# Rescheduling of the mask staging, weight pieces, down-weight loads and the first feed-forward steps across the engines

A Trainium2 kernel in raw Bass, reviewed for correctness before it was run.

## The reference

~~~python
import numpy as np
import jax
import jax.numpy as jnp
def _softmax(x, axis=-1):
    return jax.nn.softmax(x, axis=axis)
def _gelu(x):
    return jax.nn.gelu(x, approximate=True)
def _silu(x):
    return jax.nn.silu(x)
def _sigmoid(x):
    return jax.nn.sigmoid(x)
def _layernorm(x, axis=-1, eps=1e-05):
    m = jnp.mean(x, axis=axis, keepdims=True)
    v = jnp.var(x, axis=axis, keepdims=True)
    return (x - m) / jnp.sqrt(v + eps)
def _scatter_add(tgt, idx, src, axis=0):
    return tgt.at[idx].add(src)
def _segment_sum(src, seg, n):
    return jax.ops.segment_sum(src, seg, n)
kernel_name = 'mk_flamingo_gated_d1_seqx_r4_38d104'
def setup_inputs(seed: int=0):
    np.random.seed(seed)
    _w = jnp.asarray
    def _rec_inputs():
        import jax
        import jax.numpy as jnp
        _rk = jax.random.key(seed)
        x = -0.000125 + 0.9999 * jax.random.normal(jax.random.fold_in(_rk, 1), (32, 128, 512), jnp.float32)
        _lenS = 128 - jax.random.randint(jax.random.fold_in(_rk, 7), (32,), 0, max(1, 128 // 4) + 1, jnp.int32)
        _lenS2 = 128 - jax.random.randint(jax.random.fold_in(_rk, 8), (32,), 0, max(1, 128 // 4) + 1, jnp.int32)
        _ctx_2048P = jax.random.normal(jax.random.fold_in(_rk, 11), (32, 16, 512), jnp.float32)
        _ctx_2048c = jax.random.dirichlet(jax.random.fold_in(_rk, 511), 0.3 * jnp.ones((16,), jnp.float32), (32, 128))
        _ctx_2048t = jnp.einsum('bsk,bkd->bsd', _ctx_2048c, _ctx_2048P)
        _ctx_2048t = _ctx_2048t * jax.lax.rsqrt(jnp.mean(jnp.square(_ctx_2048t)) + 1e-12) * 0.953939
        ctx_2048 = -0.000514642 + 1.00011 * (_ctx_2048t + 0.3 * jax.random.normal(jax.random.fold_in(_rk, 611), (32, 128, 512), jnp.float32))
        _validS = jnp.arange(128)[None, :] < _lenS[:, None]
        _validS2 = jnp.arange(128)[None, :] < _lenS2[:, None]
        _causal = jnp.tril(jnp.ones((128, 128), dtype=bool))
        mask_BxS2_bk0 = jnp.logical_not(jnp.broadcast_to(_validS2[:, :], (32, 128)))
        _g = jax.random.normal(jax.random.fold_in(_rk, 9001), (2, 1), jnp.float32)
        _g = jnp.sign(_g) * jnp.maximum(jnp.abs(_g), 1.0) + (_g == 0) * 1.0
        g_xattn = _g[0]
        g_ffn = _g[1]
        return (x, ctx_2048, mask_BxS2_bk0, g_xattn, g_ffn)
    x, ctx_2048, mask_BxS2_bk0, g_xattn, g_ffn = _rec_inputs()
    def _L0_xattn_setup():
        import jax, jax.numpy as jnp
        import numpy as np
        key = jax.random.key(seed)
        k1, k2, k3 = jax.random.split(key, 3)
        B, S, D, M = (8, 512, 512, 128)
        hidden_states = jax.random.normal(k1, (B, S, D), dtype=jnp.float32)
        memory_tokens = jax.random.normal(k2, (B, M, D), dtype=jnp.float32)
        memory_mask = jax.random.randint(k3, (B, M), 0, 2).astype(jnp.bool_)
        return {'hidden_states': hidden_states, 'memory_tokens': memory_tokens, 'memory_mask': memory_mask}
    _L0_xattn_all = _L0_xattn_setup()
    _L0_xattn_in = {k: v for k, v in _L0_xattn_all.items() if k in ()}
    del _L0_xattn_all
    def _L0_ffn_setup():
        import jax, jax.numpy as jnp
        import numpy as np
        def _sparsify_2to4(h):
            B, S, I = h.shape
            g = h.reshape(B, S, I // 4, 4)
            a = jnp.abs(g)
            _, idx = jax.lax.top_k(a, 2)
            pos = jnp.arange(4)
            mask = (pos == idx[..., 0:1]) | (pos == idx[..., 1:2])
            return (g * mask.astype(g.dtype)).reshape(B, S, I)
        key = jax.random.key(seed)
        k1, k2, k3, k4 = jax.random.split(key, 4)
        B, S, H, I = (4, 512, 512, 2048)
        x = jax.random.normal(k1, (B, S, H), dtype=jnp.float32)
        w_gate = jax.random.normal(k2, (H, I), dtype=jnp.float32) / np.sqrt(H)
        w_up = jax.random.normal(k3, (H, I), dtype=jnp.float32) / np.sqrt(H)
        w_down = jax.random.normal(k4, (I, H), dtype=jnp.float32) / np.sqrt(I)
        return {'x': x, 'w_gate': w_gate, 'w_up': w_up, 'w_down': w_down}
    _L0_ffn_all = _L0_ffn_setup()
    _L0_ffn_in = {k: v for k, v in _L0_ffn_all.items() if k in ('w_gate', 'w_up', 'w_down')}
    del _L0_ffn_all
    return {'x': x, 'ctx_2048': ctx_2048, 'mask_BxS2_bk0': mask_BxS2_bk0, 'g_xattn': g_xattn, 'g_ffn': g_ffn, 'L0_ffn_w_gate': _L0_ffn_in['w_gate'], 'L0_ffn_w_up': _L0_ffn_in['w_up'], 'L0_ffn_w_down': _L0_ffn_in['w_down']}
def reference(x, ctx_2048, mask_BxS2_bk0, g_xattn, g_ffn, L0_ffn_w_gate, L0_ffn_w_up, L0_ffn_w_down):
    import jax
    import jax.numpy as jnp
    def _L0_xattn_ref(hidden_states, memory_tokens, memory_mask):
        import jax, jax.numpy as jnp
        import numpy as np
        B, S, D = hidden_states.shape
        scale = 1.0 / jnp.sqrt(jnp.asarray(D, hidden_states.dtype))
        scores = jnp.einsum('bsd,bmd->bsm', hidden_states, memory_tokens) * scale
        neg_inf = jnp.asarray(-1e+30, scores.dtype)
        scores = jnp.where(memory_mask[:, None, :], scores, neg_inf)
        attn = jax.nn.softmax(scores, axis=-1)
        readout = jnp.einsum('bsm,bmd->bsd', attn, memory_tokens)
        valid_b = jnp.any(memory_mask, axis=-1)
        out = jnp.where(valid_b[:, None, None], readout, jnp.zeros_like(readout))
        return out
    def _L0_ffn_ref(x, w_gate, w_up, w_down):
        import jax, jax.numpy as jnp
        import numpy as np
        def _sparsify_2to4(h):
            B, S, I = h.shape
            g = h.reshape(B, S, I // 4, 4)
            a = jnp.abs(g)
            _, idx = jax.lax.top_k(a, 2)
            pos = jnp.arange(4)
            mask = (pos == idx[..., 0:1]) | (pos == idx[..., 1:2])
            return (g * mask.astype(g.dtype)).reshape(B, S, I)
        h = jax.nn.silu(jnp.einsum('bsh,hi->bsi', x, w_gate)) * jnp.einsum('bsh,hi->bsi', x, w_up)
        h_sparse = _sparsify_2to4(h)
        return jnp.einsum('bsi,ih->bsh', h_sparse, w_down)
    x = x + jnp.tanh(g_xattn[0]) * _L0_xattn_ref(_layernorm(x, axis=-1), ctx_2048, mask_BxS2_bk0)
    x = x + jnp.tanh(g_ffn[0]) * _L0_ffn_ref(_layernorm(x, axis=-1), L0_ffn_w_gate, L0_ffn_w_up, L0_ffn_w_down)
    return x
_drawn_inputs = setup_inputs
def setup_inputs(seed=0):
    import zlib
    import numpy as np
    out = dict(_drawn_inputs(seed))
    spreads = {}
    factors = {}
    for name, (base, spread) in spreads.items():
        noise = np.random.default_rng([zlib.crc32(name.encode()), seed]).standard_normal(out[name].shape)
        drawn = base * np.exp(spread * noise) if base else spread * noise
        out[name] = jnp.asarray(drawn.astype(out[name].dtype))
    for name, factor in factors.items():
        out[name] = (out[name] * factor).astype(out[name].dtype)
    return out
~~~

## The kernel before

This version passed the check below.

Parts that the change does not touch are left out, as marked.

~~~python
from contextlib import ExitStack
import concourse.bass as bass
from concourse import mybir
F32 = mybir.dt.float32
F32R = mybir.dt.float32r
BF16 = mybir.dt.bfloat16
U8 = mybir.dt.uint8
ALU = mybir.AluOpType
ACT = mybir.ActivationFunctionType
AX = mybir.AxisListType
P = 128
B, S, D = 32, 128, 512
M = 128
I = 2048
KC = D // P
GROUP = 4
QS = 4
IQ = I // QS
HALF = 512
TILES = HALF // P
PAIRS = B * S // (2 * HALF)
STEPS = PAIRS * QS
UNITS = 2 * STEPS
BUILT = 2 * QS
PROD = 7
EPS = 1e-5
SCALE = float(D) ** -0.5
BIG = 1e30
FEW = 0.9e30
LEAST = 1e-30
RING = 8
INPUTS = 9
LAG = 7
SLOTS = B + LAG
EARLY_AT = {33: ((0, 0), (0, 1)), 34: ((1, 0),), 35: ((1, 1),), 36: ((2, 0),), 37: ((2, 1),), 38: ((3, 0),)}
EARLY = [at for n in EARLY_AT for at in EARLY_AT[n]]
W_FROM = (0, 1, 0, 4, 2, 1, 3)
X_FROM = (0, 2, 3, 0, 1, 3, 2)
X_TO = (0, 1, 5, 3, 4, 2, 6)
X_AT = {m: i for i, m in enumerate(X_TO)}
CONVERT = {1: 0, 3: 1, 4: 2, 7: 3}
KEEP = {0: (2, ALU.is_ge, 2.0), 1: (0, ALU.is_ge, 1.0), 2: (1, ALU.is_le, 0.0), 3: (3, ALU.is_le, 1.0)}
PAIR = {(0, 1): 0, (2, 3): 1, (1, 3): 2, (0, 2): 3, (1, 2): 4, (0, 3): 5}
ORDER = (1, 0)
DIRECT = ((1, 1, 5), (1, 1, 6))
PIECE_AT = {6: (0, 2), 7: (0, 3), 11: (1, 0), 12: (1, 1), 28: (1, 2), 29: (1, 3), 36: (2, 0), 37: (2, 1)}
SPREAD_AT = {5: ((0, 0),), 6: ((0, 1),), 10: ((0, 2),), 11: ((0, 3),), 21: ((1, 0),), 22: ((1, 1),)}
SPREAD1_AT = {34: (1, 2), 35: (1, 3)}
SUM_AT = {12: (0, 0), 13: (0, 1), 14: (0, 2), 15: (0, 3)}
STORE0_AT = {30 + k: k for k in range(PROD)}
W0_AT = {7: 0, 8: 1, 15: 2, 16: 3, 17: 4, 18: 5, 19: 6}
X0_AT = ({22 + i: (0, i) for i in range(3)} | {25 + i: (1, i) for i in range(3)}
         | {29 + 2 * (i - 3) + k: (k, i) for i in range(3, 7) for k in range(2)})
X0_ORDER = [X0_AT[n] for n in sorted(X0_AT)]
IDLE_TURNS = (12, 10, 6)
X0_SUMS = [at for at in X0_ORDER if at[1] > 2]
def x_count(p, k, i):
    return X0_ORDER.index((k, i)) + 1 if p == 0 else 7 * (2 * p + k) + i + 1
def x_stores(m):
# ... lines 60 to 75 left out
RELOADED = [u for u in range(BUILT, UNITS) if u % BUILT]
LAST = STEPS - 1
LAST_ROWS = [(t, slice(0, D)) for t in range(TILES - 1)] + [(TILES - 1, slice(c, c + D // 2)) for c in (0, D // 2)]
DN_BUILT = [s for s in range(STEPS) if s < QS or s % QS]
# ... lines 80 to 82 left out
def flamingo_gated(nc, x, ctx, mask, g_xattn, g_ffn, w_gate, w_up, w_down, out):
    xnT_dram = nc.dram_tensor("xnT_scratch", [PAIRS - 1, P, KC, 2 * HALF], F32).ap()
    w_dram = nc.dram_tensor("w_scratch", [BUILT, PROD, P, 8 * P], F32).ap()
    xm_dram = nc.dram_tensor("xm_scratch", [PAIRS - 1, PROD, P, 2, 2, HALF], F32).ap()
# ... lines 87 to 90 left out
    with whole:
        ARENA = 212736
        arena = whole.enter_context(nc.sbuf_tensor("arena", [P, ARENA], U8))
# ... lines 94 to 105 left out
        def sem(name):
            return whole.enter_context(nc.semaphore(name))
# ... lines 108 to 126 left out
        x1 = sb("x1", [P, 4, D], F32, 4)
        x1nT = sb("x1nT", [P, 2, KC, HALF], F32, 4)
        neg_max = sb("neg_max", [P, RING], F32, 4)
        bn6 = sb("bn6", [P, 2, 2, 6], F32, 4)
        stats = sb("stats", [P, RING, 3, 2], F32, 4)
        base3 = sb("base3", [P, RING, 3], F32, 4)
        power3 = sb("power3", [P, RING, 3], F32, 4)
        exponent3 = sb("exponent3", [P, 3], F32, 4)
        neg_mean = sb("neg_mean", [P, RING], F32, 4)
        neg_mean_rstd = sb("neg_mean_rstd", [P, RING], F32, 4)
        least = sb("least", [P, 3], F32, 4)
        minus_one = sb("minus_one", [P, 1], F32, 4)
        xattn_gate = sb("xattn_gate", [P, 1], F32, 4)
        gates_in = sb("gates_in", [P, 2], F32, 4)
        ident = sb("ident", [P, P], F32, 4)
        x_blk1 = sb("x_blk1", [P, 4, HALF], F32, 4)
        mask_in = x1nT[:, 0, 0:2].rearrange("p c n -> p (c n)").bitcast(U8)
        GROUP_M = RING * M
        sb = Place(shared)
        cp = sb("cp", [P, 2, 2, HALF], F32, 4)
        hidden = sb("hidden", [P, 2, GROUP, HALF], F32, 4)
        beats = sb("beats", [P, 6, HALF], BF16, 2)
        part = sb("part", [P, 2, HALF], BF16, 2)
        at_hi = sb.at
        h_hi = sb("h_hi", [P, 2, GROUP, HALF], F32R, 4)
        h_lo = sb("h_lo", [P, 2, GROUP, HALF], F32R, 4)
        at_dn = sb.at
        dn = sb("dn", [P, 2, GROUP, D], F32R, 4)
        x_out = sb("x_out", [P, 2, 2, HALF], F32R, 4)
        y_out = sb("y_out", [P, 4, D], F32, 4)
        dn_raw = Place(at_dn + 4 * GROUP * D)("dn_raw", [P, GROUP, D], F32, 4)
        h_abs = Place(at_hi)("h_abs", [P, 2, GROUP, HALF], F32, 4)
        sb = Place(0)
        dn_last = sb("dn_last", [P, 2, GROUP, D], F32R, 4)
        rows = sb("rows", [P, TILES, D], F32, 4)
        ps_a = [whole.enter_context(nc.psum_tensor(f"ps_a{e}", [P, HALF], F32)) for e in range(2)]
        ps_c = [whole.enter_context(nc.psum_tensor(f"ps_c{e}", [P, HALF], F32)) for e in range(2)]
        ps_d = [whole.enter_context(nc.psum_tensor(f"ps_d{e}", [P, HALF], F32)) for e in range(2)]
        ps_y = [whole.enter_context(nc.psum_tensor(f"ps_y{e}", [P, D], F32)) for e in range(2)]
# ... lines 166 to 209 left out
        def raw_at(u, blk):
            n = 2 * u + blk // 2
            return (w_raw_loaded, n + 1) if n < 5 else (w_raw_later, n - 4)
        def load_w_piece(engine, instructions, u, blk):
            wait(engine, spread_done, 4 * u + blk - 1)
            view = (gate_view, up_view)[blk // 2]
# ... lines 216 to 225 left out
        def x_raw(p, k):
            return x_blk1 if (p, k) == (0, 1) else x_blk
        def load_x_blk(sp, p, k):
            wait(sp, x_lo_done, x_count(0, 0, 6) if (p, k) == (1, 0) else 7 * (2 * p + k))
            if k == 0:
# ... lines 231 to 234 left out
        def dn_low(engine, instructions, s):
            for j in range(GROUP):
                raw, high, low = dn_places(s, j)
                engine.wait_ge(dn_hi_done, GROUP * DN_BUILT.index(s) + j + 1)
                instructions.tensor_tensor(low, raw, high.bitcast(F32), ALU.subtract).then_inc(dn_lo_done, 1)
        def spread_ready(engine, u, blk):
# ... lines 241 to 245 left out
        def raw_part(u, blk):
            g = u % 2
            return w_raw[:, blk % 2].rearrange("p c (m j) -> p j c m", j=GROUP)[:, 2 * g:2 * g + 2]
        def spread(act, u, blk):
            spread_ready(act, u, blk)
            nc.scalar.activation(w_blk[:, blk], raw_part(u, blk), ACT.Copy).then_inc(spread_done, 1)
        def w_high(act, u, k):
# ... lines 253 to 259 left out
            nc.scalar.activation(w_ring[:, k, :, 0], w_blk[:, W_FROM[k]], ACT.Copy).then_inc(w_hi_done, 1)
        def w_low(engine, instructions, u, k):
            engine.wait_ge(w_hi_done, 7 * u + k + 1)
            instructions.tensor_tensor(w_ring[:, k, :, 1], w_blk[:, W_FROM[k]], w_ring[:, k, :, 0].bitcast(F32),
# ... lines 264 to 329 left out
        def _(sp):
# ... lines 331 to 349 left out
            def load_w(u, k):
# ... lines 351 to 353 left out
                sp.dma_start(w_ring[:, k].rearrange("p e h c m -> p (e h c m)").bitcast(F32), w_dram[weights_of(u), k]
                             ).then_inc(w_loaded[k], 16)
            def load_dn(s):
                sp.wait_ge(spread_done, 4 * BUILT)
                sp.wait_ge(dn_lo_done, GROUP * DN_BUILT.index(s))
                sp.dma_start(w_raw[:].rearrange("p a b n -> p (a b n)"), down_view[weights_of(2 * s) // 2]
                             ).then_inc(dn_raw_later, 16)
            def load_xm(p, k):
# ... lines 362 to 368 left out
                sp.dma_start(xm[:, k].rearrange("p h c n -> p (h c n)").bitcast(F32),
                             xm_dram[p - 1, k].rearrange("p h c n -> p (h c n)")).then_inc(xm_loaded[k], 16)
            def load_mask(m):
                at_m = slice(m * GROUP_M, (m + 1) * GROUP_M)
                sp.dma_start(mask_in[:, at_m], mask.rearrange("b m -> (b m)")[at_m].rearrange("(a n) -> a n", a=1)
                             .to_broadcast([P, GROUP_M])).then_inc(mask_loaded[m], 16)
            for b in range(INPUTS):
                load(b)
                if b == 2:
                    load_mask(0)
                if b == 4:
                    for n, g in enumerate((g_xattn, g_ffn)):
                        sp.dma_start(gates_in[:, n:n + 1], g.rearrange("(a n) -> a n", a=1)
                                     .to_broadcast([P, 1])).then_inc(gates_loaded, 16)
                if b in (4, 5):
                    load_mask(b - 3)
                if b in (6, 7):
                    load_w_piece(sp, nc.sync, 0, b - 6)
            load_mask(3)
            for n in range(SLOTS):
                if 0 <= n - 5 < B:
                    if n - 5 + INPUTS < B:
                        load(n - 5 + INPUTS)
                    sp.wait_ge(x1_done, n - 4)
                    sp.dma_start(out[n - 5], x1[:, (n - 5) % 4]).then_inc(x1_stored[(n - 5) % 4], 16)
                b = n - LAG
                if b >= 2 * TILES and b % TILES == TILES - 1:
                    h = b // TILES
                    sp.wait_ge(nT_copied, b + 1)
                    sp.dma_start(xnT_dram[h // 2 - 1, :, :, (h % 2) * HALF:(h % 2) * HALF + HALF], x1nT[:, h % 2]
                                 ).then_inc(xnT_stored[h % 2], 16)
                if n in PIECE_AT:
                    load_w_piece(sp, nc.sync, *PIECE_AT[n])
                if n in STORE0_AT:
                    store_w(0, STORE0_AT[n])
                if n == SLOTS - 3:
                    load_x_blk(sp, 1, 0)
            for k in range(6):
                store_w(1, k)
            x_stored_at(0, 0)
            store_w(1, 6)
            store_w(2, 0)
            store_w(2, 1)
            x_stored_at(0, 1)
            for k in range(2, 6):
                store_w(2, k)
            store_w(2, 6)
            for s in range(1, STEPS):
                p = s // QS
                for half in range(2):
                    u = 2 * s + half
                    built = u + 1 < BUILT
                    if built:
                        x_stored_at(s, 2 * half)
                        for k in range(4):
                            store_w(u + 1, k)
                        if half == 0:
                            x_stored_at(s, 1)
                        for k in range(4, PROD):
                            store_w(u + 1, k)
                        if half == 1:
                            x_stored_at(s, 3)
                    else:
                        for k in range(PROD):
                            if u + 1 in RELOADED:
                                load_w(u + 1, k)
                                if k == 3:
                                    x_stored_at(s, 2 * half)
                            elif u + 1 < UNITS:
                                if s >= QS and k == PROD - 1:
                                    x_stored_at(s, 2)
                                load_xm(p + 1, k)
                                if k == 3 and p in range(1, PAIRS - 2):
                                    load_x_blk(sp, p + 2, 0)
                        if u + 1 in RELOADED:
                            x_stored_at(s, 2 * half + 1)
                        if half == 1 and s >= QS and s in DN_BUILT and s != LAST:
                            load_dn(s)
                        if half == 0 and s == LAST:
                            load_dn(s)
                if s == QS - 1:
                    load_x_blk(sp, 2, 0)
            sp.wait_ge(made[2], 2 * UNITS)
            for t in range(TILES):
                n = TILES * (2 * LAST - 1) + t
                sp.wait_ge(y_stored[n % 4], 16 * (n // 4 + 1))
            b = B - RING + TILES * ORDER[1]
            sp.dma_start(rows[:], out.rearrange("b s d -> s b d")[:, b:b + TILES]).then_inc(rows_loaded, 16)
            for i, (t, columns) in enumerate(LAST_ROWS):
                sp.wait_ge(y_added, i + 1)
                sp.dma_start(out[b + t][:, columns], rows[:, t, columns]).then_inc(rows_stored, 16)
# ... lines 460 to 463 left out
        def _(pool):
# ... lines 465 to 476 left out
            for n in range(-1, SLOTS - 1):
# ... lines 478 to 498 left out
                if n in CONVERT:
# ... lines 500 to 502 left out
                    nc.gpsimd.tensor_scalar(mask_neg[:, part_m], mask_in[:, part_m], -BIG, BIG, ALU.mult,
                                            ALU.add).then_inc(mask_neg_done, 1)
                for u, blk in SPREAD_AT.get(n, ()):
                    spread_ready(pool, u, blk)
# ... lines 507 to 516 left out
            for h in range(2):
                pool.wait_ge(xnT_stored[h], 16 * (PAIRS - 1))
            def load_dn(s):
                wait(pool, y_done, 2 * TILES * s)
                wait(pool, dn_lo_done, GROUP * s)
                nc.gpsimd.dma_start(dn_raw[:].rearrange("p j n -> p (j n)"), down_view[s]).then_inc(dn_raw_loaded, 16)
            def add_y(n):
# ... lines 524 to 549 left out
        def _(act):
# ... lines 551 to 558 left out
            for n in range(SLOTS):
# ... lines 560 to 567 left out
                if 0 <= b < B:
                    act.wait_ge(neg_max_done, b + 1)
                    wait(act, pT_done, b - 1)
                    nc.scalar.activation(probs[:, b % 2], neg_scores[:, b % 2, 0:M], ACT.Exp, bias=neg_max[:, b % RING:b % RING + 1],
                                         scale=-1.0, accum_out=stats[:, (b + 4) % RING, 2, 1:2]).then_inc(probs_done, 1)
                b = n
                if b < B:
                    wait(act, xT_done, b - 1)
                    act.wait_ge(shift_done, b + 1)
                    nc.scalar.activation(xn[:, b % 2], x_in[:, b % INPUTS], ACT.Identity,
                                         bias=neg_mean_rstd[:, (b - 1) % RING:(b - 1) % RING + 1],
                                         scale=power3[:, (b - 1) % RING, 0:1]).then_inc(xn_done, 1)
                b = n - 7
                if 0 <= b < B:
                    h = b // TILES
                    act.wait_ge(nT_done, b + 1)
                    if b < 2 * TILES:
                        for k in range(2):
                            last = nc.scalar.activation(
                                x_raw(0, k)[:].rearrange("p (a h) n -> p a h n", a=2)[:, :, h, b % TILES * P:b % TILES * P + P],
                                ps_nT.rearrange("p (a k) n -> p a k n", a=2)[:, :, k], ACT.Copy)
                    else:
                        if b == 2 * TILES:
                            act.wait_ge(mask_neg_done, B // RING)
                        if b % TILES == 0:
                            wait(act, xnT_stored[h % 2], 16 * (h // 2 - 1))
                        last = nc.scalar.activation(x1nT[:, h % 2, :, (b % TILES) * P:(b % TILES) * P + P], ps_nT,
                                                    ACT.Copy)
                    last.then_inc(nT_copied, 1)
                b = n - 3
                if 0 <= b < B:
                    if b == 0:
                        act.wait_ge(gates_loaded, 32)
                        nc.scalar.activation(xattn_gate[:], gates_in[:, 0:1], ACT.Tanh).then_inc(gates_done, 1)
                        nc.scalar.activation(ffn_gate[:], gates_in[:, 1:2], ACT.Tanh).then_inc(gates_done, 1)
                    act.wait_ge(pT_done, b + 1)
                    wait(act, av_done, b - 1)
                    if b == 0:
                        act.wait_ge(gates_done, 1)
                    nc.scalar.activation(probsT[:, b % 2], ps_pT[:, 0:P], ACT.Identity,
                                         scale=xattn_gate[:]).then_inc(pT_copied, 1)
                if n in W0_AT:
                    w_high(act, 0, W0_AT[n])
                if n in X0_AT:
                    x_high(act, 0, *X0_AT[n])
                if n == B + 3:
                    act.wait_ge(av_done, B)
                    copy_a0(0, 0)
                    copy_a0(0, 1)
                if n in SPREAD1_AT:
                    spread(act, *SPREAD1_AT[n])
                if n == SLOTS - 2:
                    copy_a1(0, 0)
                    copy_a1(0, 1)
            def copy_d0(u, e):
                j, s = tile_of(u, e), u // 2
                act.wait_ge(made[3], 2 * u + e + 1)
                wait(act, h_lo_done, kept_count(s - 1, 0, j) if s > 0 else 0)
                nc.scalar.activation(hidden[:, 1, j], ps_d[e][:], ACT.Copy).then_inc(d0_copied[e], 1)
            def silu0(u, e):
                act.wait_ge(c11_done[e], u + 1)
                nc.scalar.activation(cp[:, e, 0], cp[:, e, 0], ACT.Silu).then_inc(silu0_done[e], 1)
            def silu1(u, e):
                act.wait_ge(c12_done[e], u + 1)
                nc.scalar.activation(cp[:, e, 1], cp[:, e, 1], ACT.Silu).then_inc(silu1_done[e], 1)
            def absolute(s, order, j):
                h = ORDER[order]
                if (s, order) == (LAST, 1):
                    act.wait_ge(x_lo_done, 14 * PAIRS)
                else:
# ... lines 638 to 640 left out
            def h_high(s, order, j):
                h = ORDER[order]
                if (s, order) == (LAST, 1):
                    act.wait_ge(y_done, 2 * TILES * LAST)
                act.wait_ge(kept_done, kept_count(s, order, j))
                nc.scalar.activation(h_hi[:, h, j], hidden[:, h, j], ACT.Copy).then_inc(h_hi_done, 1)
            def dn_high(s, j):
                raw, high, low = dn_places(s, j)
                at = DN_BUILT.index(s)
# ... lines 650 to 657 left out
                nc.scalar.activation(high, raw, ACT.Copy).then_inc(dn_hi_done, 1)
            def x_high_at(s, point):
                if (at := x_point(s, point)) is not None:
                    x_high(act, *at)
# ... lines 662 to 670 left out
            for s in range(STEPS):
# ... lines 672 to 677 left out
                if s > 0:
# ... lines 679 to 690 left out
                    if s == 1:
# ... lines 692 to 698 left out
                        silu0(u, 1)
                        x_high_at(s, 0)
                    else:
                        for j in tiles:
                            h_high(s - 1, 0, j)
                        silu0(u, 0)
                        silu0(u, 1)
                        copy_a1(u, 0)
                        copy_a1(u, 1)
                        x_high_at(s, 0)
                        copy_d0(u, 0)
                        copy_d0(u, 1)
                    if s > 1 and s - 1 in DN_BUILT:
                        for j in range(GROUP):
                            dn_high(s - 1, j)
                    if building:
                        w_high(act, u + 1, 0)
                        spread(act, u + 1, 2)
                        w_high(act, u + 1, 1)
                        spread(act, u + 1, 3)
                    if s <= QS:
                        copy_y(s - 1, 0, 0)
                    if s == 1:
                        copy_y(s - 1, 0, 1)
                    for j in tiles[:2]:
                        h_high(s - 1, 1, j)
                    silu1(u, 0)
                    silu1(u, 1)
                    for t in range(TILES):
                        if t > (1 if s == 1 else 0 if s <= QS else -1):
                            copy_y(s - 1, 0, t)
                    if building:
                        for k in (2, 3, 4):
                            w_high(act, u + 1, k)
                        copy_a0(u + 1, 0)
                        copy_a0(u + 1, 1)
                        for k in (5, 6):
                            w_high(act, u + 1, k)
                    if s >= QS:
                        x_high_at(s, 1)
                else:
                    w_high(act, 1, 0)
# ... lines 741 to 746 left out
                    w_high(act, 1, 3)
                    spread(act, 2, 0)
                    w_high(act, 1, 4)
                    w_high(act, 1, 5)
                    silu1(0, 0)
                    silu1(0, 1)
                    spread(act, 2, 1)
                    for k in range(4):
                        act.wait_ge(x1_stored[k], 16 * (B // 4))
                    for k in range(2):
                        act.wait_ge(xnT_stored[k], 16 * (PAIRS - 1))
                    x_high_at(0, 0)
                    w_high(act, 1, 6)
                    copy_a0(1, 0)
                    copy_a0(1, 1)
                    spread(act, 2, 2)
                    for j in first:
                        absolute(0, 0, j)
                    w_high(act, 2, 0)
                    silu0(1, 0)
                    silu0(1, 1)
                    w_high(act, 2, 1)
                    dn_high(0, 0)
                    dn_high(0, 1)
                    copy_a1(1, 0)
                    copy_a1(1, 1)
                    dn_high(0, 2)
                    dn_high(0, 3)
                    x_high_at(0, 1)
                    spread(act, 2, 3)
                    copy_d0(1, 0)
                    copy_d0(1, 1)
                    w_high(act, 2, 2)
                    w_high(act, 2, 3)
                    w_high(act, 2, 4)
                    silu1(1, 0)
                    silu1(1, 1)
                    w_high(act, 2, 5)
                    for j in second:
                        absolute(0, 0, j)
                    w_high(act, 2, 6)
                    continue
                u = 2 * s + 1
                building = u + 1 < BUILT
                if s < QS:
                    x_high_at(s, 1)
                else:
                    copy_a0(u, 0)
                    copy_a0(u, 1)
                for j in tiles[2:]:
                    h_high(s - 1, 1, j)
                if building:
                    spread(act, u + 1, 0)
                if s == 1:
                    copy_a1(u, 0)
# ... lines 802 to 846 left out
        def _(dve):
            def aggregate(n):
                b = n - 6
                if 0 <= b < B:
                    dve.wait_ge(bn2_done, b + 1)
                    nc.vector.bn_aggr(stats[:, n % RING, 1], bn6[:, 1, b % 2]).then_inc(stats2_done, 1)
            dve.wait_ge(stats_set, 1)
            for n in range(-2, SLOTS):
# ... lines 855 to 857 left out
                if 0 <= b < B:
                    dve.wait_ge(bn1_done, b + 1)
                    nc.vector.bn_aggr(stats[:, n % RING, 0], bn6[:, 0, b % 2]).then_inc(stats1_done, 1)
                b = n - 7
                if 0 <= b < B:
                    wait(dve, nT_done, b - 1)
                    dve.wait_ge(power_done, n + 1)
                    nc.vector.tensor_scalar(x1n[:, b % 2], x1[:, b % 4], stats[:, (n - 1) % RING, 1, 0:1],
                                            power3[:, (n - 1) % RING, 1:2], ALU.subtract, ALU.mult).then_inc(x1n_done, 1)
                if n >= B:
                    aggregate(n)
# ... lines 869 to 874 left out
                if 0 <= b < B:
                    wait(dve, probs_done, b - 1)
                    dve.wait_ge(scores_done, b + 1)
                    if b % RING == 0:
                        dve.wait_ge(mask_neg_done, b // RING + 1)
                    nc.vector.scalar_tensor_tensor(neg_scores[:, b % 2, 0:M], ps_sc[b % 2][:, 0:M], -SCALE,
                                                   mask_neg[:, b * M:b * M + M], ALU.mult, ALU.add).then_inc(neg_scores_done, 1)
# ... lines 882 to 906 left out
            def add_c11(u, e):
                dve.wait_ge(made[1], 2 * u + e + 1)
                dve.wait_ge(a0_copied[e], u + 1)
                nc.vector.tensor_tensor(cp[:, e, 0], ps_c[e][:], cp[:, e, 0], ALU.add).then_inc(c11_done[e], 1)
            def add_c22(u, e):
                j = tile_of(u, e)
                dve.wait_ge(made[4], 2 * u + e + 1)
                dve.wait_ge(d0_copied[e], u + 1)
                nc.vector.tensor_tensor(hidden[:, 1, j], ps_a[e][:], hidden[:, 1, j], ALU.add).then_inc(c22_done[e], 1)
            def add_c12(u, e):
                dve.wait_ge(made[5], 2 * u + e + 1)
                dve.wait_ge(a1_copied[e], u + 1)
                nc.vector.tensor_tensor(cp[:, e, 1], ps_d[e][:], cp[:, e, 1], ALU.add).then_inc(c12_done[e], 1)
            def gated0(u, e):
                j = tile_of(u, e)
                dve.wait_ge(made[6], 2 * u + e + 1)
                dve.wait_ge(silu0_done[e], u + 1)
                wait(dve, h_lo_done, kept_count(u // 2 - 1, 1, j) if u > 1 else 0)
                nc.vector.tensor_tensor(hidden[:, 0, j], ps_a[e][:], cp[:, e, 0], ALU.mult).then_inc(h0_done[e], 1)
            def gated1(u, e):
                j = tile_of(u, e)
                dve.wait_ge(silu1_done[e], u + 1)
                dve.wait_ge(c22_done[e], u + 1)
                nc.vector.tensor_tensor(hidden[:, 1, j], hidden[:, 1, j], cp[:, e, 1], ALU.mult).then_inc(h1_done[e], 1)
            def compare(s, order, pairs):
                hs = 2 * s + order
                h = ORDER[order]
                for i, j in pairs:
                    dve.wait_ge(abs_done, GROUP * hs + max(abs_place(s, order, i), abs_place(s, order, j)) + 1)
                    wait(dve, kept_done, GROUP * hs)
                    nc.vector.tensor_tensor(beats[:, PAIR[i, j]], abs_of(s, order)[:, i], abs_of(s, order)[:, j],
                                            ALU.is_ge).then_inc(beats_done, 1)
            REST = ((0, 2), (1, 2), (0, 3), (1, 3))
            def count_wins(s, order):
# ... lines 941 to 949 left out
                nc.vector.tensor_tensor(beats[:, 2:4], beats[:, 2:4],
                                        beats[:, PAIR[1, 2]:PAIR[1, 2] + 1].to_broadcast([P, 2, HALF]),
                                        ALU.add).then_inc(wins_done, 1)
            def keep(s, order, tiles):
                hs = 2 * s + order
                h = ORDER[order]
                dve.wait_ge(wins_done, hs + 1)
                for j in tiles:
                    at, test, bound = KEEP[j]
                    wins = (beats[:, 2], beats[:, 3], part[:, 0], part[:, 1])[at]
                    nc.vector.scalar_tensor_tensor(hidden[:, h, j], wins, bound, hidden[:, h, j], test,
                                                   ALU.mult).then_inc(kept_done, 1)
            def h_low(s, order, j):
                hs = 2 * s + order
                h = ORDER[order]
                dve.wait_ge(h_hi_done, kept_count(s, order, j))
                nc.vector.tensor_tensor(h_lo[:, h, j], hidden[:, h, j], h_hi[:, h, j].bitcast(F32),
                                        ALU.subtract).then_inc(h_lo_done, 1)
            def x_low_at(s, point):
                if (at := x_point(s, point)) is not None:
                    p, k, i = at
                    x_low(dve, nc.vector, p, k, i)
                    x_sum(dve, p, k, i + 1)
            for s in range(STEPS):
# ... lines 974 to 977 left out
                building = u + 1 < BUILT
                tiles = kept_order(s - 1)
                if s > 1:
                    add_c11(u, 0)
                    add_c11(u, 1)
                    for j in tiles:
                        h_low(s - 1, 0, j)
                    compare(s - 1, 1, first + second + REST[:2])
                    if s > QS:
                        x_low_at(s, 0)
                    add_c22(u, 0)
                    add_c22(u, 1)
                    if s <= QS:
                        dn_low(dve, nc.vector, s - 1)
                        x_low_at(s, 0)
                    compare(s - 1, 1, REST[2:])
                    if s > QS and s - 1 in DN_BUILT:
                        dn_low(dve, nc.vector, s - 1)
                    count_wins(s - 1, 1)
                    keep(s - 1, 1, tiles[:2])
                    add_c12(u, 0)
                    add_c12(u, 1)
                    for j in tiles[:2]:
                        h_low(s - 1, 1, j)
                elif s == 1:
                    for j in tiles:
                        h_low(0, 0, j)
                    w_low(dve, nc.vector, 2, 6)
                    add_c11(2, 0)
                    add_c11(2, 1)
                    add_c22(u, 0)
                    add_c22(u, 1)
                    compare(0, 1, first + second)
                    compare(0, 1, REST)
                    add_c12(u, 0)
                    add_c12(u, 1)
                    count_wins(0, 1)
                    keep(0, 1, tiles[:2])
                    for j in tiles[:2]:
                        h_low(0, 1, j)
                if s > 0:
                    gated0(u, 0)
                    gated1(u, 0)
                    gated0(u, 1)
                    gated1(u, 1)
                    if building:
                        w_low(dve, nc.vector, u + 1, 0)
                        w_low(dve, nc.vector, u + 1, 1)
                        for i in range(4):
                            w_sum(dve, u + 1, i)
                        for k in range(2, 4):
                            w_low(dve, nc.vector, u + 1, k)
                    if s == 1:
                        x_low_at(s, 0)
                    if s >= QS:
                        x_low_at(s, 1)
                else:
                    add_c11(0, 0)
                    add_c11(0, 1)
                    w_low(dve, nc.vector, 1, 0)
                    w_sum(dve, 1, 2)
                    w_low(dve, nc.vector, 1, 1)
                    w_sum(dve, 1, 3)
                    w_low(dve, nc.vector, 1, 2)
                    add_c22(0, 0)
                    add_c22(0, 1)
                    w_low(dve, nc.vector, 1, 3)
                    w_low(dve, nc.vector, 1, 4)
                    add_c12(0, 0)
                    add_c12(0, 1)
                    w_low(dve, nc.vector, 1, 5)
                    gated0(0, 0)
                    gated0(0, 1)
                    gated1(0, 0)
                    gated1(0, 1)
                    x_low_at(0, 0)
                    w_low(dve, nc.vector, 1, 6)
                    add_c11(1, 0)
                    add_c11(1, 1)
                    w_low(dve, nc.vector, 2, 0)
                    compare(0, 0, first)
                    w_low(dve, nc.vector, 2, 1)
                    dn_low(dve, nc.vector, 0)
                    x_low_at(0, 1)
                    w_sum(dve, 2, 0)
                    w_sum(dve, 2, 1)
                    add_c22(1, 0)
                    add_c22(1, 1)
                    w_sum(dve, 2, 2)
                    w_sum(dve, 2, 3)
                    w_low(dve, nc.vector, 2, 2)
                    w_low(dve, nc.vector, 2, 3)
                    add_c12(1, 0)
                    gated0(1, 0)
                    add_c12(1, 1)
                    gated0(1, 1)
                    w_low(dve, nc.vector, 2, 4)
                    gated1(1, 0)
                    gated1(1, 1)
                    w_low(dve, nc.vector, 2, 5)
                    compare(0, 0, REST + second)
                    count_wins(0, 0)
                    keep(0, 0, kept_order(0))
                    continue
                u = 2 * s + 1
                building = u + 1 < BUILT
                keep(s - 1, 1, tiles[2:])
                add_c11(u, 0)
                add_c11(u, 1)
                if s < QS:
                    x_low_at(s, 1)
                if u < BUILT:
                    for k in range(4, PROD):
                        w_low(dve, nc.vector, u, k)
                for j in tiles[2:]:
                    h_low(s - 1, 1, j)
                compare(s, 0, first)
                x_low_at(s, 2)
                add_c22(u, 0)
                add_c22(u, 1)
                add_c12(u, 0)
                add_c12(u, 1)
                gated0(u, 0)
                gated1(u, 0)
# ... lines 1102 to 1141 left out
        def _(pe):
# ... lines 1143 to 1247 left out
            def down(s, order):
                hs = 2 * s + order
                h = ORDER[order]
                if s in DN_BUILT:
                    pe.wait_ge(dn_lo_done, GROUP * (DN_BUILT.index(s) + 1))
                right = dn_last if s == LAST else dn
                for t in range(TILES):
# ... lines 1255 to 1283 left out
INS = ["x", "ctx_2048", "mask_BxS2_bk0", "g_xattn", "g_ffn", "L0_ffn_w_gate", "L0_ffn_w_up", "L0_ffn_w_down"]
def kernel(**inputs):
# ... lines 1286 to 1290 left out
    for name in INS:
        a = np.ascontiguousarray(inputs[name])
        arrays[f"in_{name}"] = a
        args.append(nc.dram_tensor(f"in_{name}", a.shape, mybir.dt.from_np(a.dtype), kind="ExternalInput").ap())
    args.append(nc.dram_tensor("out_rows", (B, S, D), F32, kind="ExternalOutput").ap())
# ... lines 1296 to 1299 left out
~~~

## The change

The change tightens the hand-written schedule of the fused gated cross-attention and sparse feed-forward kernel. The mask bytes move out of `x1nT` into the seventh product slot at the bottom of the arena, so the last mask group can be loaded and converted later, and weight pieces and spreads are spaced out in the attention phase. The down-projection weights of later steps are fetched half a step earlier, with their low parts and the first output copy pulled forward to match. In steps 0 and 1 the combining, SiLU and gating work is reordered so that the PSUM banks are released sooner for the tensor engine.

~~~diff
--- before.py
+++ after.py
@@ -37,15 +37,15 @@
 W_FROM = (0, 1, 0, 4, 2, 1, 3)
 X_FROM = (0, 2, 3, 0, 1, 3, 2)
 X_TO = (0, 1, 5, 3, 4, 2, 6)
 X_AT = {m: i for i, m in enumerate(X_TO)}
-CONVERT = {1: 0, 3: 1, 4: 2, 7: 3}
+CONVERT = {1: 0, 3: 1, 4: 2, 21: 3}
 KEEP = {0: (2, ALU.is_ge, 2.0), 1: (0, ALU.is_ge, 1.0), 2: (1, ALU.is_le, 0.0), 3: (3, ALU.is_le, 1.0)}
 PAIR = {(0, 1): 0, (2, 3): 1, (1, 3): 2, (0, 2): 3, (1, 2): 4, (0, 3): 5}
 ORDER = (1, 0)
 DIRECT = ((1, 1, 5), (1, 1, 6))
-PIECE_AT = {6: (0, 2), 7: (0, 3), 11: (1, 0), 12: (1, 1), 28: (1, 2), 29: (1, 3), 36: (2, 0), 37: (2, 1)}
-SPREAD_AT = {5: ((0, 0),), 6: ((0, 1),), 10: ((0, 2),), 11: ((0, 3),), 21: ((1, 0),), 22: ((1, 1),)}
+PIECE_AT = {6: (0, 2), 8: (0, 3), 12: (1, 0), 13: (1, 1), 28: (1, 2), 30: (1, 3), 36: (2, 0)}
+SPREAD_AT = {5: ((0, 0),), 7: ((0, 1),), 10: ((0, 2),), 11: ((0, 3),), 22: ((1, 0),), 29: ((1, 1),)}
 SPREAD1_AT = {34: (1, 2), 35: (1, 3)}
 SUM_AT = {12: (0, 0), 13: (0, 1), 14: (0, 2), 15: (0, 3)}
 STORE0_AT = {30 + k: k for k in range(PROD)}
 W0_AT = {7: 0, 8: 1, 15: 2, 16: 3, 17: 4, 18: 5, 19: 6}
@@ -139,9 +139,9 @@
         xattn_gate = sb("xattn_gate", [P, 1], F32, 4)
         gates_in = sb("gates_in", [P, 2], F32, 4)
         ident = sb("ident", [P, P], F32, 4)
         x_blk1 = sb("x_blk1", [P, 4, HALF], F32, 4)
-        mask_in = x1nT[:, 0, 0:2].rearrange("p c n -> p (c n)").bitcast(U8)
+        mask_in = Place((PROD - 1) * 4 * 4 * HALF)("mask_in", [P, B * M], U8, 1)
         GROUP_M = RING * M
         sb = Place(shared)
         cp = sb("cp", [P, 2, 2, HALF], F32, 4)
         hidden = sb("hidden", [P, 2, GROUP, HALF], F32, 4)
@@ -383,9 +383,8 @@
                 if b in (4, 5):
                     load_mask(b - 3)
                 if b in (6, 7):
                     load_w_piece(sp, nc.sync, 0, b - 6)
-            load_mask(3)
             for n in range(SLOTS):
                 if 0 <= n - 5 < B:
                     if n - 5 + INPUTS < B:
                         load(n - 5 + INPUTS)
@@ -398,12 +397,14 @@
                     sp.dma_start(xnT_dram[h // 2 - 1, :, :, (h % 2) * HALF:(h % 2) * HALF + HALF], x1nT[:, h % 2]
                                  ).then_inc(xnT_stored[h % 2], 16)
                 if n in PIECE_AT:
                     load_w_piece(sp, nc.sync, *PIECE_AT[n])
+                if n == 14:
+                    load_mask(3)
                 if n in STORE0_AT:
                     store_w(0, STORE0_AT[n])
-                if n == SLOTS - 3:
-                    load_x_blk(sp, 1, 0)
+            load_w_piece(sp, nc.sync, 2, 1)
+            load_x_blk(sp, 1, 0)
             for k in range(6):
                 store_w(1, k)
             x_stored_at(0, 0)
             store_w(1, 6)
@@ -441,11 +442,9 @@
                                 if k == 3 and p in range(1, PAIRS - 2):
                                     load_x_blk(sp, p + 2, 0)
                         if u + 1 in RELOADED:
                             x_stored_at(s, 2 * half + 1)
-                        if half == 1 and s >= QS and s in DN_BUILT and s != LAST:
-                            load_dn(s)
-                        if half == 0 and s == LAST:
+                        if half == 0 and s >= QS and s in DN_BUILT:
                             load_dn(s)
                 if s == QS - 1:
                     load_x_blk(sp, 2, 0)
             sp.wait_ge(made[2], 2 * UNITS)
@@ -586,10 +585,8 @@
                             last = nc.scalar.activation(
                                 x_raw(0, k)[:].rearrange("p (a h) n -> p a h n", a=2)[:, :, h, b % TILES * P:b % TILES * P + P],
                                 ps_nT.rearrange("p (a k) n -> p a k n", a=2)[:, :, k], ACT.Copy)
                     else:
-                        if b == 2 * TILES:
-                            act.wait_ge(mask_neg_done, B // RING)
                         if b % TILES == 0:
                             wait(act, xnT_stored[h % 2], 16 * (h // 2 - 1))
                         last = nc.scalar.activation(x1nT[:, h % 2, :, (b % TILES) * P:(b % TILES) * P + P], ps_nT,
                                                     ACT.Copy)
@@ -608,8 +605,10 @@
                                          scale=xattn_gate[:]).then_inc(pT_copied, 1)
                 if n in W0_AT:
                     w_high(act, 0, W0_AT[n])
                 if n in X0_AT:
+                    if X0_AT[n] == (0, 6):
+                        act.wait_ge(mask_neg_done, B // RING)
                     x_high(act, 0, *X0_AT[n])
                 if n == B + 3:
                     act.wait_ge(av_done, B)
                     copy_a0(0, 0)
@@ -715,18 +714,21 @@
                         w_high(act, u + 1, 0)
                         spread(act, u + 1, 2)
                         w_high(act, u + 1, 1)
                         spread(act, u + 1, 3)
-                    if s <= QS:
+                    if s <= QS or s - 1 in DN_BUILT:
                         copy_y(s - 1, 0, 0)
                     if s == 1:
+                        silu1(u, 0)
+                        silu1(u, 1)
                         copy_y(s - 1, 0, 1)
                     for j in tiles[:2]:
                         h_high(s - 1, 1, j)
-                    silu1(u, 0)
-                    silu1(u, 1)
+                    if s > 1:
+                        silu1(u, 0)
+                        silu1(u, 1)
                     for t in range(TILES):
-                        if t > (1 if s == 1 else 0 if s <= QS else -1):
+                        if t > (1 if s == 1 else 0 if s <= QS or s - 1 in DN_BUILT else -1):
                             copy_y(s - 1, 0, t)
                     if building:
                         for k in (2, 3, 4):
                             w_high(act, u + 1, k)
@@ -765,23 +767,21 @@
                     w_high(act, 2, 0)
                     silu0(1, 0)
                     silu0(1, 1)
                     w_high(act, 2, 1)
-                    dn_high(0, 0)
-                    dn_high(0, 1)
                     copy_a1(1, 0)
                     copy_a1(1, 1)
-                    dn_high(0, 2)
-                    dn_high(0, 3)
-                    x_high_at(0, 1)
-                    spread(act, 2, 3)
+                    for j in range(GROUP):
+                        dn_high(0, j)
                     copy_d0(1, 0)
                     copy_d0(1, 1)
+                    spread(act, 2, 3)
+                    x_high_at(0, 1)
+                    silu1(1, 0)
+                    silu1(1, 1)
                     w_high(act, 2, 2)
                     w_high(act, 2, 3)
                     w_high(act, 2, 4)
-                    silu1(1, 0)
-                    silu1(1, 1)
                     w_high(act, 2, 5)
                     for j in second:
                         absolute(0, 0, j)
                     w_high(act, 2, 6)
@@ -989,38 +989,45 @@
                     add_c22(u, 1)
                     if s <= QS:
                         dn_low(dve, nc.vector, s - 1)
                         x_low_at(s, 0)
-                    compare(s - 1, 1, REST[2:])
                     if s > QS and s - 1 in DN_BUILT:
                         dn_low(dve, nc.vector, s - 1)
+                    compare(s - 1, 1, REST[2:])
                     count_wins(s - 1, 1)
                     keep(s - 1, 1, tiles[:2])
                     add_c12(u, 0)
                     add_c12(u, 1)
                     for j in tiles[:2]:
                         h_low(s - 1, 1, j)
                 elif s == 1:
-                    for j in tiles:
-                        h_low(0, 0, j)
                     w_low(dve, nc.vector, 2, 6)
                     add_c11(2, 0)
                     add_c11(2, 1)
+                    for j in tiles[:2]:
+                        h_low(0, 0, j)
                     add_c22(u, 0)
                     add_c22(u, 1)
+                    for j in tiles[2:]:
+                        h_low(0, 0, j)
                     compare(0, 1, first + second)
                     compare(0, 1, REST)
                     add_c12(u, 0)
                     add_c12(u, 1)
                     count_wins(0, 1)
                     keep(0, 1, tiles[:2])
+                    gated0(u, 0)
+                    gated0(u, 1)
+                    gated1(u, 0)
+                    gated1(u, 1)
                     for j in tiles[:2]:
                         h_low(0, 1, j)
-                if s > 0:
+                if s > 1:
                     gated0(u, 0)
                     gated1(u, 0)
                     gated0(u, 1)
                     gated1(u, 1)
+                if s > 0:
                     if building:
                         w_low(dve, nc.vector, u + 1, 0)
                         w_low(dve, nc.vector, u + 1, 1)
                         for i in range(4):
@@ -1043,12 +1050,12 @@
                     add_c22(0, 1)
                     w_low(dve, nc.vector, 1, 3)
                     w_low(dve, nc.vector, 1, 4)
                     add_c12(0, 0)
+                    gated0(0, 0)
                     add_c12(0, 1)
+                    gated0(0, 1)
                     w_low(dve, nc.vector, 1, 5)
-                    gated0(0, 0)
-                    gated0(0, 1)
                     gated1(0, 0)
                     gated1(0, 1)
                     x_low_at(0, 0)
                     w_low(dve, nc.vector, 1, 6)
@@ -1057,24 +1064,24 @@
                     w_low(dve, nc.vector, 2, 0)
                     compare(0, 0, first)
                     w_low(dve, nc.vector, 2, 1)
                     dn_low(dve, nc.vector, 0)
-                    x_low_at(0, 1)
+                    add_c22(1, 0)
+                    add_c22(1, 1)
                     w_sum(dve, 2, 0)
                     w_sum(dve, 2, 1)
-                    add_c22(1, 0)
-                    add_c22(1, 1)
+                    add_c12(1, 0)
+                    add_c12(1, 1)
                     w_sum(dve, 2, 2)
                     w_sum(dve, 2, 3)
+                    gated0(1, 0)
+                    gated0(1, 1)
                     w_low(dve, nc.vector, 2, 2)
-                    w_low(dve, nc.vector, 2, 3)
-                    add_c12(1, 0)
-                    gated0(1, 0)
-                    add_c12(1, 1)
-                    gated0(1, 1)
-                    w_low(dve, nc.vector, 2, 4)
                     gated1(1, 0)
                     gated1(1, 1)
+                    w_low(dve, nc.vector, 2, 3)
+                    x_low_at(0, 1)
+                    w_low(dve, nc.vector, 2, 4)
                     w_low(dve, nc.vector, 2, 5)
                     compare(0, 0, REST + second)
                     count_wins(0, 0)
                     keep(0, 0, kept_order(0))
~~~

## The check

The check is the build for the chip, then a run in the instruction-level simulator with its race detector on. The run must end, and the outputs must be finite and agree with the reference within bounds. The ways it can end:

A. it passes
B. a data race: two accesses to the same memory (SBUF, PSUM or DRAM) that nothing orders, a PSUM bank conflict among them
C. a semaphore race: a wait that different increments can meet, or an increment or clear that is not ordered with a wait and can change what the wait sees
D. deadlock or hang: instructions wait on each other for ever, whether the build finds the cycle, the simulator stops, or the run times out
E. NaN or inf turns up in an output or on the way
F. wrong values: finite, but they differ from the reference by more than the check allows
G. a read of memory that was never written or still holds another tile's data, or an access out of bounds
H. the build refuses the kernel: no space, an operand or instruction that the hardware rules do not allow, or a check of the builder such as low-precision accumulation
I. the chip stops the program with an error

## The review, before the run

**Least trusted: the VectorE order in step `s == 1`.** The new branch runs `keep(0, 1, tiles[:2])`, then `gated0(u, 0)`, `gated0(u, 1)`, `gated1(u, 0)`, `gated1(u, 1)`, and only then `h_low(0, 1, j)` for `tiles[:2]`. Before the change, `h_low` came ahead of the gating.

Here `u = 2`. The unchanged `gated0` contains `wait(dve, h_lo_done, kept_count(u // 2 - 1, 1, j) if u > 1 else 0)`, which becomes `kept_count(0, 1, j)`. That wait protects a real dependence. `ORDER = (1, 0)`, so order 1 lives in `hidden[:, 0, j]`. `h_low(0, 1, j)` reads that tile, and `gated0(2, e)` overwrites it.

Counting `h_lo_done`:
- The only increment shown is in `h_low`, which VectorE issues.
- When `gated0(2, 0)` is reached, only the four calls `h_low(0, 0, j)` have run, so the value is 4.
- Order 1 of step 0 starts after `GROUP * 1 = 4`, so `kept_count(0, 1, j)` is at least 5 for every `j`. `h_low` uses the same count against `h_hi_done`, so a smaller value would already have been wrong before.
- The fifth increment belongs to an `h_low(0, 1, ...)` that sits later in VectorE's own in-order stream.

VectorE therefore waits for itself. ScalarE can still finish `silu1` and `h_high(0, 1, ...)`, but neither increments `h_lo_done`. `h0_done` for unit 2 never arrives, so the other engines back up behind it. Dropping the wait would not help, because the kept values would be overwritten before their low part was taken.

**The other split in that branch is safe.** `add_c22(2, e)` now sits between the two halves of `h_low(0, 0, ...)`. It needs `copy_d0`, which waits for `kept_count(0, 0, tile_of(2, e))`. The old order ran `gated0(2, e)` with only `tiles[:2]` lowered, so those two tiles are unit 2's tiles. Their low parts come first.

**Mask staging.** The offset is `6 * 8192 = 49152` bytes, the high half of `xm[:, 6]` if `xm` starts at zero. The final `rows` at 16384, guarded by `made[2]`, agrees with that. The first writer there is `x_high(act, 0, 0, 6)` at `n = 35`, now behind `act.wait_ge(mask_neg_done, B // RING)`. The `(1, 6)` write follows on the same engine. Group 3 is loaded at SP `n = 14` and converted at pool `n = 21`, ahead of block 24. The placement lines are hidden, so a small overlap risk remains.

**Weight pieces.**
- Piece (0,3) waits for spread count 2, from pool `n = 7`.
- Piece (1,1) waits for 4, from pool `n = 11`.
- Piece (1,3) waits for 6, from pool `n = 29`.
- Piece (2,1) waits for 8, from ScalarE `n = 35`.
- ScalarE's spreads at 34 and 35 follow pool 29 through `shift_done`, so the mixed increments of `spread_done` stay ordered.

**Down weights.** `load_dn(s)` in half 0 still waits for all earlier `dn_lo_done`. The preceding `dn_low` on VectorE needs only unit `2 * s`, whose weights SP loaded earlier. The last step already used this position.

**Early `copy_y(s - 1, 0, 0)` for `s > QS`.** It follows `dn_high`, and `dn_low` now precedes the last compares. It needs nothing from `silu1`, provided the hidden tensor-engine order places `down` before the next unit. Earlier steps already ran that way.

**Step 0.** `add_c22(1)`, `add_c12(1)` and `gated0(1)` each have their ScalarE producers earlier in that stream. For units 0 and 1 the `h_lo_done` count is 0, so moving `gated0` there is legal. The same kind of move is not legal at unit 2.

**Shapes and numerics.** `mask_in` keeps its 4096 bytes as U8. No arithmetic changed.

A 6%, B 3%, C 1%, D 87%, E 0.5%, F 1%, G 0.5%, H 0.5%, I 0.5%

Forecast: D

## The result

The version deadlocked.

~~~text
DeadlockException: Deadlock detected!
simulate(): machine quiescent with 6 timeline(s) still parked — deadlock:
  core 0 I-1411: parked on SemWait { wait: SyncWait { sync_type: semaphore, id: 164, ant_name: Some("spread_done"), wait_mode: sem_ge_imm, wait_value: Some(17), wait_reg: None }, receive_overhead_ns: 8 }
  core 0 I-2498: parked on SemWait { wait: SyncWait { sync_type: semaphore, id: 165, ant_name: Some("sums_done"), wait_mode: sem_ge_imm, wait_value: Some(15), wait_reg: None }, receive_overhead_ns: 4 }
  core 0 I-359: parked on SemWait { wait: SyncWait { sync_type: semaphore, id: 185, ant_name: Some("x_lo_done"), wait_mode: sem_ge_imm, wait_value: Some(17), wait_reg: None }, receive_overhead_ns: 0 }
  core 0 I-5539: parked on SemWait { wait: SyncWait { sync_type: semaphore, id: 233, ant_name: Some("h_lo_done"), wait_mode: sem_ge_imm, wait_value: Some(5), wait_reg: None }, receive_overhead_ns: 7 }
  core 0 I-5542: parked on DeviceAcquire { device: Engine { engine: DVE, component: WAIT_STAGE }, role: OTHER, parts: DeviceParts { mask: 65535, mode: 0 } }
  core 0 I-9422: parked on SemWait { wait: SyncWait { sync_type: semaphore, id: 167, ant_name: Some("w_lo_done"), wait_mode: sem_ge_imm, wait_value: Some(22), wait_reg: None }, receive_overhead_ns: 12 }
  Core 0: DVE waits for an instruction of its own.
  Core 0: DVE is stuck at I-5539 (TensorTensor, kernel.py:925): h_lo_done (Sem233) is 4 and must be >= 5. DVE I-5551 (TensorTensor, kernel.py:966) would add 1, but comes 7 instructions after this wait, on the same engine; 123 more instructions would add to it.
  Core 0: SP is stuck at I-359 (DMACopy, kernel.py:340): x_lo_done (Sem185) is 16 and must be >= 17. DVE I-5573 (TensorTensor, kernel.py:302) would add 1, but comes 19 instructions after I-5539, where DVE is stuck; 39 more instructions would add to it.
  Core 0: ACT is stuck at I-2498 (EventSemaphore, just before kernel.py:260): sums_done (Sem165) is 12 and must be >= 15. DVE I-5559 (TensorTensor, kernel.py:268) would add 1, but comes 11 instructions after I-5539, where DVE is stuck; 19 more instructions would add to it.
  Core 0: PE is stuck at I-9422 (EventSemaphore, just before kernel.py:1188): w_lo_done (Sem167) is 21 and must be >= 22. DVE I-5555 (TensorTensor, kernel.py:263) would add 1, but comes 9 instructions after I-5539, where DVE is stuck; 34 more instructions would add to it.
[cut]
~~~

## The repair

A later version passed the same check. Against the failing version:

~~~diff
--- before.py
+++ after.py
@@ -714,26 +714,25 @@
                         w_high(act, u + 1, 0)
                         spread(act, u + 1, 2)
                         w_high(act, u + 1, 1)
                         spread(act, u + 1, 3)
                     if s <= QS or s - 1 in DN_BUILT:
                         copy_y(s - 1, 0, 0)
                     if s == 1:
                         silu1(u, 0)
                         silu1(u, 1)
-                        copy_y(s - 1, 0, 1)
                     for j in tiles[:2]:
                         h_high(s - 1, 1, j)
                     if s > 1:
                         silu1(u, 0)
                         silu1(u, 1)
                     for t in range(TILES):
-                        if t > (1 if s == 1 else 0 if s <= QS or s - 1 in DN_BUILT else -1):
+                        if t > (0 if s <= QS or s - 1 in DN_BUILT else -1):
                             copy_y(s - 1, 0, t)
                     if building:
                         for k in (2, 3, 4):
                             w_high(act, u + 1, k)
                         copy_a0(u + 1, 0)
                         copy_a0(u + 1, 1)
                         for k in (5, 6):
                             w_high(act, u + 1, k)
                     if s >= QS:
@@ -1009,24 +1008,23 @@
                     add_c22(u, 1)
                     for j in tiles[2:]:
                         h_low(0, 0, j)
                     compare(0, 1, first + second)
                     compare(0, 1, REST)
                     add_c12(u, 0)
                     add_c12(u, 1)
                     count_wins(0, 1)
                     keep(0, 1, tiles[:2])
-                    gated0(u, 0)
-                    gated0(u, 1)
+                    for e, j in enumerate(tiles[:2]):
+                        h_low(0, 1, j)
+                        gated0(u, e)
                     gated1(u, 0)
                     gated1(u, 1)
-                    for j in tiles[:2]:
-                        h_low(0, 1, j)
                 if s > 1:
                     gated0(u, 0)
                     gated1(u, 0)
                     gated0(u, 1)
                     gated1(u, 1)
                 if s > 0:
                     if building:
                         w_low(dve, nc.vector, u + 1, 0)
                         w_low(dve, nc.vector, u + 1, 1)
~~~

## Which parts matter

Each of these was run through the same check:

- only the part of the repair at lines 723 to 723 (from `copy_y(s - 1, 0, 1)`) of the failing version: read memory that it had not written, or went out of bounds ("RuntimeError: Attempt to read data for sbuf tensor y_out_90 (id: 48) accessed memory that's potentially conflicting with /   - x_blk1_80 (line 102, ")
- only the part of the repair at lines 730 to 730 (from `if t > (1 if s == 1 else 0 if s <= QS or s - 1 in DN_BUILT else -1):`) of the failing version: failed with a data race ("RaceCondition: Single-core race (core 0) / WRITE(y_out_90) without proper synchronization with prior op WRITE(y_out_90) which is Activation instruction #300, but this WRITE is only synchronized with Activation instructions through #289. / Prior Instruction I-2487 : ACT Activation wait:S[y_done]>=2 out=[dt.float32@y_out_90_set+512:[[2048, 128], [1, 512]]] in=[dt.float32@ps_y1_set:[[512, 128], [1, 512]], 0, dt.float32@ffn_gate_54_set:[[1, 128], [1, 1]], 0] func=ActivationFunctionType.Identity  update:S[y_copied]++1")
- only the part of the repair at lines 1018 to 1023 (from `gated0(u, 0)`) of the failing version: passed the check

## Why

**Code order on VectorE.** In the `elif s == 1:` branch, with `u = 2`, the failing version issues:

1. `h_low(0, 0, j)` for `tiles[:2]`, later for `tiles[2:]`;
2. `keep(0, 1, tiles[:2])`;
3. `gated0(u, 0)`, `gated0(u, 1)`, `gated1(u, 0)`, `gated1(u, 1)`;
4. `h_low(0, 1, j)` for `tiles[:2]`.

The waiter is `gated0(u, 0)` in step 3. The holder is the first `h_low(0, 1, j)` in step 4. The waiter stands first, on the same engine.

**Arithmetic.** `gated0` contains `wait(dve, h_lo_done, kept_count(u // 2 - 1, 1, j) if u > 1 else 0)`. At `u = 2` this is `kept_count(0, 1, j)`. The four calls in step 1 leave `h_lo_done` at 4. Step 0's order 1 starts its count after those four, so its first tile has count 5. Only `h_low` increments `h_lo_done` in the code shown.

The tool reports these numbers: "h_lo_done (Sem233) is 4 and must be >= 5". It also says that I-5551 at kernel.py:966 "comes 7 instructions after this wait, on the same engine". VectorE waits for an instruction that it cannot reach.

**The other engines stop behind it.**
- PE needs `w_lo_done` at 22, which is 7 * 3 + 1, the first `w_low` of unit 3. That call comes after the gating.
- ACT needs `sums_done` at 15.
- SP needs `x_lo_done` at 17.

The tool places the next increment of each later in VectorE's stream, after I-5539.

**The wait guards real data.** `ORDER = (1, 0)`, so `h_low(0, 1, j)` reads `hidden[:, 0, j]`, and `gated0(2, e)` overwrites that tile. Deleting the wait would replace the kept values before their low part is taken (not run).

**What cures it.** The repair's VectorE part, lines 1018 to 1023, passed the check alone. It runs `h_low(0, 1, j)` and then `gated0(u, e)` for each tile. The first `h_low` raises the count to 5 before the first gate needs 5, and the second serves the second gate. Read precedes overwrite and the wait stays, so this is a cure and not a silenced check.

**What does not matter here.** The ScalarE lines at 723 and 730 have nothing to do with the deadlock. Together they move `copy_y(0, 0, 1)` from before `h_high` into the later loop. Each alone breaks something else.
- Without line 723's call, and with the loop still skipping `t = 1`, that copy is missing. The run failed on a read of `y_out`.
- With only the loop bound changed, the copy runs twice. The run failed on two unordered writes of `y_out`.

Both of those runs still had the faulty VectorE order, but stopped on their own error. The two ScalarE parts together, without the VectorE part, were not run.

**Not settled.** The body of `kept_count` is left out; the reported value 5 fits the reading above. The listing is cut, so the engine parked at I-1411 on `spread_done` is not named. Whether moving `copy_y` gains time is not shown.

## On a chip

A chip would hang too: the wait is carried by an instruction of the program, and the Trainium skill's page "TensorE: Matmul & The Clock Gate" describes the vector engine's queue as strictly first in, first out, so the later increment could never overtake it. By the skill's "Debugging Trainium Hangs", such an execute ends as `NRT_TIMEOUT` or status 1204; no chip run is shown.

## The review in hindsight

The review named the right letter, place and semaphore. The deciding step was to expand the unchanged wait inside `gated0` at `u = 2`, and then to count `h_lo_done` up to that point of VectorE's own stream: "only the four calls `h_low(0, 0, j)` have run, so the value is 4". It also checked that the wait was needed, by following `ORDER` to `hidden[:, 0, j]`.

It bounded `kept_count(0, 1, j)` as at least 5 without seeing its body, because order 1 starts after `GROUP * 1 = 4`; it cross-checked this with the same count in `h_low`, which the old version already relied on. The tool's value of 5 agrees.

One detail was off. The review said "`h0_done` for unit 2 never arrives, so the other engines back up behind it". The report shows ACT, PE and SP stopped on `sums_done`, `w_lo_done` and `x_lo_done` instead. Those increments come from work that follows the gating in VectorE's stream. The forecast did not depend on it.

The places it left with a small doubt, such as the hidden placement of `mask_in`, held in this check: the VectorE part of the repair alone passed with the rest of the change in place.

## What to carry to other kernels

When a call moves earlier in one engine's stream, expand the waits inside the helper with the actual arguments of that trip. For each wait, count the increments already issued above it, and see whether the next one is lower down on the same engine. A move that is legal in the first trip, where the wait is zero, can be a self-deadlock in the next. Before loosening such a wait, check whether the call overwrites a buffer that the displaced call still reads; if it does, keep the wait and restore the order of read and overwrite tile by tile.
